# Per-unit loading and conversion of the one-hot ids: half-batch ring buffers for raw_ids and ids_wide, with the id loads re-placed in the sync queue

A Trainium2 kernel in raw Bass, reviewed for correctness before it was run.

## The reference

~~~python
import numpy as np
import jax
import jax.numpy as jnp
def _softmax(x, axis=-1):
    return jax.nn.softmax(x, axis=axis)
def _gelu(x):
    return jax.nn.gelu(x, approximate=True)
def _silu(x):
    return jax.nn.silu(x)
def _sigmoid(x):
    return jax.nn.sigmoid(x)
def _layernorm(x, axis=-1, eps=1e-05):
    m = jnp.mean(x, axis=axis, keepdims=True)
    v = jnp.var(x, axis=axis, keepdims=True)
    return (x - m) / jnp.sqrt(v + eps)
def _scatter_add(tgt, idx, src, axis=0):
    return tgt.at[idx].add(src)
def _segment_sum(src, seg, n):
    return jax.ops.segment_sum(src, seg, n)
kernel_name = 'mk_dlrm_tower_d1_rec_r8_ce2d71'
def setup_inputs(seed: int=0):
    np.random.seed(seed)
    _w = jnp.asarray
    def _rec_inputs():
        import jax
        import jax.numpy as jnp
        _tk = jax.random.key(seed)
        dense_ctx = jax.random.normal(jax.random.fold_in(_tk, 190), (512, 16), jnp.float32)
        ids = jnp.stack([jax.random.randint(jax.random.fold_in(_tk, 200 + f), (512,), 0, v, jnp.int32) for f, v in enumerate([1000, 125000, 1250, 1250, 1250, 12500, 1000, 1000, 12500, 12500, 1000, 12500, 12500, 1000, 1000, 12500, 1250, 1000, 1250, 12500, 1250, 12500, 1250, 1250, 1250, 1250, 1250])], axis=1)
        tbl_0 = 0.05 * jax.random.normal(jax.random.fold_in(_tk, 500 + 0), (1000, 128), jnp.float32)
        tbl_1 = 0.05 * jax.random.normal(jax.random.fold_in(_tk, 500 + 1), (125000, 128), jnp.float32)
        tbl_2 = 0.05 * jax.random.normal(jax.random.fold_in(_tk, 500 + 2), (1250, 128), jnp.float32)
        tbl_3 = 0.05 * jax.random.normal(jax.random.fold_in(_tk, 500 + 3), (1250, 128), jnp.float32)
        tbl_4 = 0.05 * jax.random.normal(jax.random.fold_in(_tk, 500 + 4), (1250, 128), jnp.float32)
        tbl_5 = 0.05 * jax.random.normal(jax.random.fold_in(_tk, 500 + 5), (12500, 128), jnp.float32)
        tbl_6 = 0.05 * jax.random.normal(jax.random.fold_in(_tk, 500 + 6), (1000, 128), jnp.float32)
        tbl_7 = 0.05 * jax.random.normal(jax.random.fold_in(_tk, 500 + 7), (1000, 128), jnp.float32)
        tbl_8 = 0.05 * jax.random.normal(jax.random.fold_in(_tk, 500 + 8), (12500, 128), jnp.float32)
        tbl_9 = 0.05 * jax.random.normal(jax.random.fold_in(_tk, 500 + 9), (12500, 128), jnp.float32)
        tbl_10 = 0.05 * jax.random.normal(jax.random.fold_in(_tk, 500 + 10), (1000, 128), jnp.float32)
        tbl_11 = 0.05 * jax.random.normal(jax.random.fold_in(_tk, 500 + 11), (12500, 128), jnp.float32)
        tbl_12 = 0.05 * jax.random.normal(jax.random.fold_in(_tk, 500 + 12), (12500, 128), jnp.float32)
        tbl_13 = 0.05 * jax.random.normal(jax.random.fold_in(_tk, 500 + 13), (1000, 128), jnp.float32)
        tbl_14 = 0.05 * jax.random.normal(jax.random.fold_in(_tk, 500 + 14), (1000, 128), jnp.float32)
        tbl_15 = 0.05 * jax.random.normal(jax.random.fold_in(_tk, 500 + 15), (12500, 128), jnp.float32)
        tbl_16 = 0.05 * jax.random.normal(jax.random.fold_in(_tk, 500 + 16), (1250, 128), jnp.float32)
        tbl_17 = 0.05 * jax.random.normal(jax.random.fold_in(_tk, 500 + 17), (1000, 128), jnp.float32)
        tbl_18 = 0.05 * jax.random.normal(jax.random.fold_in(_tk, 500 + 18), (1250, 128), jnp.float32)
        tbl_19 = 0.05 * jax.random.normal(jax.random.fold_in(_tk, 500 + 19), (12500, 128), jnp.float32)
        tbl_20 = 0.05 * jax.random.normal(jax.random.fold_in(_tk, 500 + 20), (1250, 128), jnp.float32)
        tbl_21 = 0.05 * jax.random.normal(jax.random.fold_in(_tk, 500 + 21), (12500, 128), jnp.float32)
        tbl_22 = 0.05 * jax.random.normal(jax.random.fold_in(_tk, 500 + 22), (1250, 128), jnp.float32)
        tbl_23 = 0.05 * jax.random.normal(jax.random.fold_in(_tk, 500 + 23), (1250, 128), jnp.float32)
        tbl_24 = 0.05 * jax.random.normal(jax.random.fold_in(_tk, 500 + 24), (1250, 128), jnp.float32)
        tbl_25 = 0.05 * jax.random.normal(jax.random.fold_in(_tk, 500 + 25), (1250, 128), jnp.float32)
        tbl_26 = 0.05 * jax.random.normal(jax.random.fold_in(_tk, 500 + 26), (1250, 128), jnp.float32)
        _rk = jax.random.fold_in(_tk, 7)
        W_top1 = 0.0521996 * jax.random.normal(jax.random.fold_in(_tk, 801), (367, 512), jnp.float32)
        W_top2 = 0.0441942 * jax.random.normal(jax.random.fold_in(_tk, 802), (512, 256), jnp.float32)
        W_top3 = 0.0625 * jax.random.normal(jax.random.fold_in(_tk, 803), (256, 1), jnp.float32)
        b_top1 = jnp.zeros((512,), jnp.float32)
        b_top2 = jnp.zeros((256,), jnp.float32)
        return (dense_ctx, ids, tbl_0, tbl_1, tbl_2, tbl_3, tbl_4, tbl_5, tbl_6, tbl_7, tbl_8, tbl_9, tbl_10, tbl_11, tbl_12, tbl_13, tbl_14, tbl_15, tbl_16, tbl_17, tbl_18, tbl_19, tbl_20, tbl_21, tbl_22, tbl_23, tbl_24, tbl_25, tbl_26, W_top1, b_top1, W_top2, b_top2, W_top3)
    dense_ctx, ids, tbl_0, tbl_1, tbl_2, tbl_3, tbl_4, tbl_5, tbl_6, tbl_7, tbl_8, tbl_9, tbl_10, tbl_11, tbl_12, tbl_13, tbl_14, tbl_15, tbl_16, tbl_17, tbl_18, tbl_19, tbl_20, tbl_21, tbl_22, tbl_23, tbl_24, tbl_25, tbl_26, W_top1, b_top1, W_top2, b_top2, W_top3 = _rec_inputs()
    def _L0_rec_setup():
        import jax, jax.numpy as jnp
        import numpy as np
        NUM_FEATURES = 27
        EMBED_DIM = 128
        BATCH = 4096
        key = jax.random.key(seed)
        inputs = jax.random.normal(key, (BATCH, NUM_FEATURES, EMBED_DIM), dtype=jnp.float32)
        return {'inputs': inputs}
    _L0_rec_all = _L0_rec_setup()
    _L0_rec_in = {k: v for k, v in _L0_rec_all.items() if k in ()}
    del _L0_rec_all
    return {'dense_ctx': dense_ctx, 'ids': ids, 'tbl_0': tbl_0, 'tbl_1': tbl_1, 'tbl_2': tbl_2, 'tbl_3': tbl_3, 'tbl_4': tbl_4, 'tbl_5': tbl_5, 'tbl_6': tbl_6, 'tbl_7': tbl_7, 'tbl_8': tbl_8, 'tbl_9': tbl_9, 'tbl_10': tbl_10, 'tbl_11': tbl_11, 'tbl_12': tbl_12, 'tbl_13': tbl_13, 'tbl_14': tbl_14, 'tbl_15': tbl_15, 'tbl_16': tbl_16, 'tbl_17': tbl_17, 'tbl_18': tbl_18, 'tbl_19': tbl_19, 'tbl_20': tbl_20, 'tbl_21': tbl_21, 'tbl_22': tbl_22, 'tbl_23': tbl_23, 'tbl_24': tbl_24, 'tbl_25': tbl_25, 'tbl_26': tbl_26, 'W_top1': W_top1, 'b_top1': b_top1, 'W_top2': W_top2, 'b_top2': b_top2, 'W_top3': W_top3}
def reference(dense_ctx, ids, tbl_0, tbl_1, tbl_2, tbl_3, tbl_4, tbl_5, tbl_6, tbl_7, tbl_8, tbl_9, tbl_10, tbl_11, tbl_12, tbl_13, tbl_14, tbl_15, tbl_16, tbl_17, tbl_18, tbl_19, tbl_20, tbl_21, tbl_22, tbl_23, tbl_24, tbl_25, tbl_26, W_top1, b_top1, W_top2, b_top2, W_top3):
    import jax
    import jax.numpy as jnp
    def _L0_rec_ref(inputs):
        import jax, jax.numpy as jnp
        import numpy as np
        NUM_FEATURES = 27
        EMBED_DIM = 128
        BATCH = 4096
        interactions = jnp.einsum('bnd,bmd->bnm', inputs, inputs)
        n = inputs.shape[1]
        i, j = jnp.triu_indices(n, k=1)
        return interactions[:, i, j]
    e = jnp.stack([tbl_0[ids[:, 0]], tbl_1[ids[:, 1]], tbl_2[ids[:, 2]], tbl_3[ids[:, 3]], tbl_4[ids[:, 4]], tbl_5[ids[:, 5]], tbl_6[ids[:, 6]], tbl_7[ids[:, 7]], tbl_8[ids[:, 8]], tbl_9[ids[:, 9]], tbl_10[ids[:, 10]], tbl_11[ids[:, 11]], tbl_12[ids[:, 12]], tbl_13[ids[:, 13]], tbl_14[ids[:, 14]], tbl_15[ids[:, 15]], tbl_16[ids[:, 16]], tbl_17[ids[:, 17]], tbl_18[ids[:, 18]], tbl_19[ids[:, 19]], tbl_20[ids[:, 20]], tbl_21[ids[:, 21]], tbl_22[ids[:, 22]], tbl_23[ids[:, 23]], tbl_24[ids[:, 24]], tbl_25[ids[:, 25]], tbl_26[ids[:, 26]]], axis=1)
    z = _L0_rec_ref(e)
    z = z.reshape(z.shape[0], -1)
    h = jnp.concatenate([z, dense_ctx], axis=1)
    h = jnp.maximum(h @ W_top1 + b_top1, 0.0)
    h = jnp.maximum(h @ W_top2 + b_top2, 0.0)
    y = h @ W_top3
    return y
_drawn_inputs = setup_inputs
def setup_inputs(seed=0):
    import zlib
    import numpy as np
    out = dict(_drawn_inputs(seed))
    spreads = {'b_top1': (0.0, 0.1), 'b_top2': (0.0, 0.1)}
    factors = {}
    for name, (base, spread) in spreads.items():
        noise = np.random.default_rng([zlib.crc32(name.encode()), seed]).standard_normal(out[name].shape)
        drawn = base * np.exp(spread * noise) if base else spread * noise
        out[name] = jnp.asarray(drawn.astype(out[name].dtype))
    for name, factor in factors.items():
        out[name] = (out[name] * factor).astype(out[name].dtype)
    return out
~~~

## The kernel before

This version passed the check below.

~~~python
import concourse.bass as bass
from concourse import mybir
from contextlib import ExitStack
VOCAB = [1000, 125000, 1250, 1250, 1250, 12500, 1000, 1000, 12500, 12500, 1000, 12500, 12500, 1000, 1000,
         12500, 1250, 1000, 1250, 12500, 1250, 12500, 1250, 1250, 1250, 1250, 1250]
NF = len(VOCAB)
P = 128
BATCH = 512
BT = BATCH // P
FP = 32
S = 4
NG = P // S
JQ = 3
NC = NF // JQ
IN = NF - 1
WIDE = (S - 1) * FP + IN
NI = [min(JQ * (c + 1) - 1, IN) for c in range(NC)]
ROW0 = [sum(NI[:c]) for c in range(NC + 1)]
ZR = ROW0[NC]
DENSE = 16
DENSE_PRODUCTS = ((0, 0), (0, 1), (1, 0), (1, 1), (0, 2), (2, 0))
H1, H2 = 512, 256
M1, M2 = H1 // P, H2 // P
KP = 125
SMALL = [f for f in range(NF) if VOCAB[f] == 1000]
LARGER = [f for f in range(NF) if VOCAB[f] == 1250][:1]
ONEHOT = SMALL + LARGER
KT = [VOCAB[f] // KP for f in ONEHOT]
NO, NO0 = len(ONEHOT), len(SMALL)
TILE0 = [sum(KT[:t]) if t < NO0 else 2 * KT[0] * (t - NO0) for t in range(NO)]
GATHER = [f for f in range(NF) if f not in ONEHOT]
ORDER = GATHER + ONEHOT[::-1]
NGA = [NF - NO0, NF - NO]
CH = 4
CHUNKS = [[list(range(a, min(a + CH, NGA[b // 2]))) for a in range(0, NGA[b // 2], CH)] for b in range(BT)]
CHUNKS[-1][-1:] = [CHUNKS[-1][-1][:-1], CHUNKS[-1][-1][-1:]]
CHUNK0 = [sum(len(CHUNKS[a]) for a in range(b)) for b in range(BT + 1)]
UNITS = [(0, t) for t in range(NO0)] + [(1, t) for t in range(NO)]
HALF = BATCH // 2
KG = 2
GROUP0 = [sum(KT[t] // KG for _, t in UNITS[:u]) for u in range(len(UNITS) + 1)]
RING = 5
WARM = 13
AHEAD = 2
SPLIT_AT = [t - AHEAD if t < NO0 else NO0 + 2 * (t - NO0) + 4 for t in range(NO)]
ROWS = 6
RAW = 3
SETS = 8
SQ = NG // SETS
EARLY = 1
ALTERNATE = NO0 + EARLY
FILL = {
    0: dict(first=(1, 1, 0), second=(1, 1, 0), layer1=(1, 1, 0), layer2=(1, 2, 0), layer3=(0, 0, 1)),
    1: dict(first=(1, 1, 0), second=(1, 1, 0), layer1=(1, 1, 0), layer2=(0, 2, 0), layer3=(0, 0, 1)),
    2: dict(first=(0, 1, 0), second=(0, 1, 0), layer1=(0, 1, 0), layer2=(0, 1, 0), layer3=(0, 2, 0)),
    3: dict(first=(0, 0, 0), second=(0, 0, 0), layer1=(0, 0, 0), layer2=(0, 0, 0), layer3=(0, 0, 0)),
}
def order():
    units = [("look_up", u, 0) for u in range(len(UNITS))]
    chunks = [[("rows", b, c) for c in range(len(CHUNKS[b]))] for b in range(BT)] + [[]]
    def take(queue, n):
        taken = queue[:n]
        del queue[:n]
        return taken
    out = take(units, 2)
    while len(units) > NO:
        out += take(units, 1) + take(chunks[0], 1)
    for _ in range(EARLY):
        out += take(units, 1) + take(chunks[0], 1)
    out += chunks[0]
    sets = [[("dots", b, h) for h in range(SETS)] for b in range(BT)] + [[]]
    for b in range(BT):
        out += sets[b]
        for stage in ("first", "second", "layer1", "layer2", "layer3"):
            n_units, n_chunks, n_sets = FILL[b][stage]
            out += take(units, n_units) + take(chunks[b + 1], n_chunks) + take(sets[b + 1], n_sets)
            out.append((stage, b, 0))
        if b == 1:
            out += units
        out += chunks[b + 1]
    return out
ORDER_OF_STAGES = order()
def count_before(kind, stage):
    return sum(x[0] == kind for x in ORDER_OF_STAGES[:ORDER_OF_STAGES.index(stage)])
def compare_ahead(stages):
    units = [x for x in stages if x[0] == "look_up"]
    out = [units[0]]
    for x in stages:
        if x[0] != "look_up":
            out.append(x)
        elif x != units[-1]:
            out.append(units[units.index(x) + 1])
    return out
def tower(nc, tables, gather_ids, onehot_ids, minus_first_rows, identity, dense_t, w_dense, w1, b1, w2, b2, w3, y):
    fp32, fp32r, fp16, i32 = mybir.dt.float32, mybir.dt.float32r, mybir.dt.float16, mybir.dt.int32
    bf16 = mybir.dt.bfloat16
    ALU = mybir.AluOpType
    ACT = mybir.ActivationFunctionType
    with ExitStack() as ctx:
        def sb(name, shape, dt):
            return ctx.enter_context(nc.sbuf_tensor(name, shape, dt))
        def sem(name):
            return ctx.enter_context(nc.semaphore(name))
        ids_sb = sb("ids_sb", [P, BT, NF], i32)
        ident = sb("ident", [P, P], fp32)
        minus_row0 = sb("minus_row0", [P, 2], fp32)
        warm = sb("warm", [P, BATCH], bf16)
        scratch = sb("scratch", [P, 1], bf16)
        w1_sb = sb("w1_sb", [ZR, JQ, H1], fp32)
        parts = sb("parts", [2 * DENSE, 3, BATCH], bf16)
        denseK = sb("denseK", [len(DENSE_PRODUCTS) * DENSE, BATCH], bf16)
        w_denseK = sb("w_denseK", [len(DENSE_PRODUCTS) * DENSE, H1], bf16)
        b1_sb = sb("b1_sb", [P, M1], fp32)
        w2_sb = sb("w2_sb", [P, M1, H2], fp32)
        b2_sb = sb("b2_sb", [P, M2], fp32)
        w3_sb = sb("w3_sb", [P, M2], fp32)
        rows = sb("rows", [P, ROWS, CH, P], fp32)
        rowsT = sb("rowsT", [P, BATCH, FP], fp32)
        raw = sb("raw", [KP, RAW, max(KT) * P], fp32)
        top = sb("top", [KP, sum(KT[:NO0]), P], fp32r)
        low = sb("low", [KP, sum(KT[:NO0]), P], fp32r)
        raw_ids = sb("raw_ids", [P, RAW, BATCH], i32)
        ids_wide = sb("ids_wide", [KP, NO, BATCH], fp16)
        hot = sb("hot", [KP, RING, KG, HALF], fp32r)
        dots = sb("dots", [WIDE, 2, NF, NG], fp32)
        dotsQ = sb("dotsQ", [JQ * NG, S, ZR], fp32)
        dotsT = sb("dotsT", [ZR, JQ, BATCH], fp32)
        dense = dotsT[0:2 * DENSE, 0, :]
        rest = dotsT[0:2 * DENSE, 1, :]
        h1 = sb("h1", [P, M1, P], fp32)
        h2 = sb("h2", [P, M2, P], fp32)
        y_sb = sb("y_sb", [1, BATCH], fp32)
        ps = ctx.enter_context(nc.psum_tensor("ps", [P, 8, 512], fp32))
        TR = [0, 1]
        DOT = [4, 5]
        Q0, Q1, Z0, Z1 = 6, 7, 2, 3
        FIRST = [(Q0, (0, 1, 2)), (Q1, (3, 4)), (Z0, (5, 6)), (Z1, (7, 8))]
        HID = [Z0, Z1, Q0, Q1]
        def acc(u):
            return ps[:, DOT[0] if u >= ALTERNATE else Q1 if u % 2 else Z1, 0:HALF]
        ids_in = sem("ids_in")
        ident_in = sem("ident_in")
        row0_in = sem("row0_in")
        raw_ids_in = [sem(f"raw_ids_in{t}") for t in range(NO)]
        mlp_in = sem("mlp_in")
        dense_in = sem("dense_in")
        parts_ready = sem("parts_ready")
        denseK_in = sem("denseK_in")
        raw_in = [sem(f"raw_in{t}") for t in range(NO)]
        rows_in = [[sem(f"rows_in{b}_{c}") for c in range(len(CHUNKS[b]))] for b in range(BT)]
        warm_ready = sem("warm_ready")
        pads_zero = sem("pads_zero")
        ids_stored = sem("ids_stored")
        top_ready = sem("top_ready")
        low_ready = sem("low_ready")
        hot_ready = sem("hot_ready")
        hot_used = sem("hot_used")
        acc_stored = sem("acc_stored")
        tr_ready = sem("tr_ready")
        tr_stored = sem("tr_stored")
        dots_ready = sem("dots_ready")
        dots_dve_stored = sem("dots_dve_stored")
        dots_act_stored = sem("dots_act_stored")
        q_ready = sem("q_ready")
        q_dve_stored = sem("q_dve_stored")
        q_act_stored = sem("q_act_stored")
        z_ready = sem("z_ready")
        z_dve_stored = sem("z_dve_stored")
        z_act_stored = sem("z_act_stored")
        h1_ready = sem("h1_ready")
        h1_dve_stored = sem("h1_dve_stored")
        h1_act_stored = sem("h1_act_stored")
        h2_ready = sem("h2_ready")
        h2_dve_stored = sem("h2_dve_stored")
        h2_act_stored = sem("h2_act_stored")
        y_ready = sem("y_ready")
        y_stored = sem("y_stored")
        y_out = sem("y_out")
        block = ctx.enter_context(nc.Block())
        @block.sync
        def _(sp):
            def load_ids(t):
                src = onehot_ids[t:t + 1, :].broadcast_to([P, BATCH])
                sp.dma_start(raw_ids[:, t % RAW, :], src).then_inc(raw_ids_in[t], 16)
            def load_table(t):
                src = tables[ONEHOT[t]].rearrange("(p k) d -> p (k d)", k=KT[t])
                for a, b in ((0, 120), (120, KP)):
                    sp.dma_start(raw[a:b, t % RAW, 0:KT[t] * P], src[a:b, :]).then_inc(raw_in[t], 16)
            sp.dma_start(ids_sb[:], gather_ids).then_inc(ids_in, 16)
            sp.dma_start(minus_row0[:], minus_first_rows).then_inc(row0_in, 16)
            load_table(0)
            for t in range(1, NO0):
                if t >= RAW:
                    sp.wait_ge(ids_stored, t - RAW + 1)
                load_ids(t)
                if t >= RAW:
                    sp.wait_ge(low_ready, t - RAW + 1)
                load_table(t)
                if t == 1:
                    sp.dma_start(ident[:], identity).then_inc(ident_in, 16)
            sp.dma_start(dotsT[0:DENSE, 0, :], dense_t).then_inc(dense_in, 16)
            sp.dma_start(dotsT[DENSE:2 * DENSE, 0, :], w_dense).then_inc(dense_in, 16)
            sp.wait_ge(acc_stored, NO0)
            for q in range(JQ):
                sp.dma_start(w1_sb[:, q, :], w1[:, q, :]).then_inc(mlp_in, 16)
            for dst, src in ((b1_sb[:], b1), (w2_sb[:], w2), (b2_sb[:], b2), (w3_sb[:], w3)):
                sp.dma_start(dst, src).then_inc(mlp_in, 16)
            sp.wait_ge(parts_ready, 4)
            for n, (a, b) in enumerate(DENSE_PRODUCTS):
                rows_n = slice(n * DENSE, (n + 1) * DENSE)
                sp.dma_start(denseK[rows_n, :], parts[0:DENSE, a, :]).then_inc(denseK_in, 16)
                sp.dma_start(w_denseK[rows_n, :], parts[DENSE:2 * DENSE, b, :]).then_inc(denseK_in, 16)
            for t in range(NO0, NO):
                sp.wait_ge(ids_stored, t - RAW + 1)
                load_ids(t)
                sp.wait_ge(low_ready, t - RAW + 1)
                load_table(t)
            sp.wait_ge(y_stored, BT)
            sp.dma_start(y, y_sb[:]).then_inc(y_out, 16)
            sp.wait_ge(y_out, 16)
        @block.gpsimd
        def _(pool):
            pool.wait_ge(ids_in, 16)
            for b in range(BT):
                for c, chunk in enumerate(CHUNKS[b]):
                    i = CHUNK0[b] + c
                    if i >= ROWS:
                        pool.wait_ge(tr_ready, i - ROWS + 1)
                    for k, n in enumerate(chunk):
                        f = ORDER[n]
                        nc.gpsimd.indirect_dma_start(
                            out=rows[:, i % ROWS, k, :], out_offset=None, in_=tables[f],
                            in_offset=bass.IndirectOffsetOnAxis(ap=ids_sb[:, b, f:f + 1], axis=0),
                        ).then_inc(rows_in[b][c], 16)
        @block.tensor
        def _(pe):
            def keep_warm(n):
                for _ in range(n):
                    nc.tensor.matmul(ps[:, DOT[0], :], warm[:, 0:P], warm[:], start=True, stop=True)
            def look_up(u):
                half, t = UNITS[u]
                if half == 0 or t >= NO0:
                    pe.wait_ge(top_ready, t + 1)
                    pe.wait_ge(low_ready, t + 1)
                if u < ALTERNATE:
                    if u >= 2:
                        pe.wait_ge(acc_stored, u - 1)
                else:
                    if u > ALTERNATE:
                        pe.wait_ge(acc_stored, u)
                    sets = count_before("dots", ("look_up", u, 0))
                    if sets:
                        pe.wait_ge(dots_dve_stored, (sets - 1) // 2 * 2 + 1)
                        pe.wait_ge(dots_act_stored, (sets - 1) // 2 * 2 + 1)
                for k in range(KT[t]):
                    i, n = GROUP0[u] + k // KG, k % KG
                    if n == 0:
                        pe.wait_ge(hot_ready, i + 1)
                    hot_k = hot[:, i % RING, n, :]
                    nc.tensor.matmul(acc(u), top[:, TILE0[t] + k, :], hot_k, start=(k == 0), stop=False)
                    last = nc.tensor.matmul(acc(u), low[:, TILE0[t] + k, :], hot_k, start=False,
                                            stop=(k == KT[t] - 1))
                    if n == KG - 1:
                        last.then_inc(hot_used, 1)
            def transpose_rows(b, c):
                i = CHUNK0[b] + c
                if i == 0:
                    pe.wait_ge(ident_in, 16)
                pe.wait_ge(rows_in[b][c], 16 * len(CHUNKS[b][c]))
                if i >= 2:
                    pe.wait_ge(tr_stored, i - 1)
                for n in range(len(CHUNKS[b][c])):
                    last = nc.tensor.transpose(ps[:, TR[i % 2], n * P:(n + 1) * P], rows[:, i % ROWS, n, :], ident[:])
                last.then_inc(tr_ready, 1)
            def multiply_rows(b, h):
                i = b * SETS + h
                if h == 0:
                    pe.wait_ge(pads_zero, 1)
                    pe.wait_ge(tr_stored, CHUNK0[b + 1])
                    pe.wait_ge(acc_stored, len(UNITS) if b >= 2 else NO0)
                units = count_before("look_up", ("dots", b, h))
                if i % 2 == 0 and units > ALTERNATE:
                    pe.wait_ge(acc_stored, units)
                if i >= 2:
                    pe.wait_ge(dots_dve_stored, i - 1)
                    pe.wait_ge(dots_act_stored, i - 1)
                for g in range(SQ):
                    at = b * P + (h * SQ + g) * S
                    four = rowsT[:, at:at + S, :]
                    out = ps[0:WIDE, DOT[i % 2], g * S * NF:(g + 1) * S * NF].rearrange("p (s j) -> p s j", s=S)
                    last = nc.tensor.matmul(out, four.rearrange("p s f -> p (s f)")[:, 0:WIDE], four[:, :, 0:NF],
                                            start=True, stop=True)
                last.then_inc(dots_ready, 1)
            def first_transposes(b):
                pe.wait_ge(dots_dve_stored, (b + 1) * SETS)
                pe.wait_ge(dots_act_stored, (b + 1) * SETS)
                if b:
                    pe.wait_ge(y_stored, b)
                for bank, sets in FIRST:
                    for n, c in enumerate(sets):
                        last = nc.tensor.transpose(ps[0:JQ * NG, bank, n * P:n * P + WIDE],
                                                   dots[:, b % 2, c * JQ:(c + 1) * JQ, :].rearrange("p q g -> p (q g)"),
                                                   ident[0:WIDE, 0:WIDE])
                    last.then_inc(q_ready, 1)
            def second_transposes(b):
                pe.wait_ge(q_dve_stored, b + 1)
                pe.wait_ge(q_act_stored, b + 1)
                for bank, pair in ((Q0, (0, 1)), (Q1, (2, 3))):
                    for n, s in enumerate(pair):
                        last = nc.tensor.transpose(ps[0:ZR, bank, n * JQ * NG:(n + 1) * JQ * NG],
                                                   dotsQ[:, s, :], ident[0:JQ * NG, 0:JQ * NG])
                    last.then_inc(z_ready, 1)
            def layer1(b):
                if b == 0:
                    pe.wait_ge(mlp_in, (JQ + 4) * 16)
                for m in range(M1):
                    for q in range(JQ):
                        if m == 0:
                            pe.wait_ge(z_dve_stored, JQ * b + q + 1)
                            pe.wait_ge(z_act_stored, JQ * b + q + 1)
                        nc.tensor.matmul(ps[:, HID[m], 0:P], w1_sb[:, q, m * P:(m + 1) * P],
                                         dotsT[:, q, b * P:(b + 1) * P], start=(q == 0), stop=False)
                    if b == 0 and m == 0:
                        pe.wait_ge(denseK_in, 2 * len(DENSE_PRODUCTS) * 16)
                    last = nc.tensor.matmul(ps[:, HID[m], 0:P], w_denseK[:, m * P:(m + 1) * P],
                                            denseK[:, b * P:(b + 1) * P], start=False, stop=True)
                    last.then_inc(h1_ready, 1)
            def layer2(b):
                seen = 0
                for m, k in ((0, 0), (0, 1), (0, 2), (1, 0), (0, 3), (1, 1), (1, 2), (1, 3)):
                    if k == seen:
                        pe.wait_ge((h1_dve_stored, h1_act_stored)[k % 2], 2 * b + k // 2 + 1)
                        seen += 1
                    last = nc.tensor.matmul(ps[:, HID[m], 0:P], w2_sb[:, k, m * P:(m + 1) * P],
                                            h1[:, k, :], start=(k == 0), stop=(k == M1 - 1))
                    if k == M1 - 1:
                        last.then_inc(h2_ready, 1)
            def layer3(b):
                for k in range(M2):
                    pe.wait_ge((h2_dve_stored, h2_act_stored)[k], b + 1)
                    last = nc.tensor.matmul(ps[0:1, Q0, 0:P], w3_sb[:, k:k + 1], h2[:, k, :],
                                            start=(k == 0), stop=(k == M2 - 1))
                last.then_inc(y_ready, 1)
            pe.wait_ge(warm_ready, 1)
            keep_warm(WARM)
            for stage, b, n in ORDER_OF_STAGES:
                if stage == "look_up":
                    look_up(b)
                elif stage == "rows":
                    transpose_rows(b, n)
                elif stage == "dots":
                    multiply_rows(b, n)
                elif stage == "first":
                    first_transposes(b)
                elif stage == "second":
                    second_transposes(b)
                elif stage == "layer1":
                    layer1(b)
                elif stage == "layer2":
                    layer2(b)
                else:
                    layer3(b)
        def store_dots(copy, b, h, lanes):
            for s in lanes:
                part = slice(s * FP, min((s + 1) * FP, WIDE))
                src = ps[part, DOT[(b * SETS + h) % 2], 0:SQ * S * NF].rearrange(
                    "p (g s j) -> p j g s", g=SQ, s=S)[:, :, :, s]
                last = copy(dots[part, b % 2, :, h * SQ:(h + 1) * SQ], src)
            return last
        def store_first(wait, copy, b, places):
            for place in places:
                bank, sets = FIRST[place]
                wait(q_ready, len(FIRST) * b + place + 1)
                for n, c in enumerate(sets):
                    src = ps[0:JQ * NG, bank, n * P:(n + 1) * P].rearrange("p (s i) -> p s i", s=S)
                    last = copy(dotsQ[:, :, ROW0[c]:ROW0[c + 1]], src[:, :, 0:NI[c]])
            return last
        def store_second(copy, b, pair, q):
            src = ps[0:ZR, (Q0, Q1)[pair], 0:2 * JQ * NG].rearrange("p (s q g) -> p q s g", s=2, q=JQ)
            dst = dotsT[0:ZR, :, b * P + pair * 2 * NG:b * P + (pair + 1) * 2 * NG]
            return copy(dst.rearrange("p q (s g) -> p q s g", s=2)[:, q], src[:, q])
        @block.scalar
        def _(act):
            def take_top(t):
                act.wait_ge(raw_in[t], 32)
                if t >= NO0:
                    act.wait_ge(hot_used, GROUP0[NO0 + 2 * (t - NO0) + 2])
                nc.scalar.copy(top[:, TILE0[t]:TILE0[t] + KT[t], :].rearrange("p k d -> p (k d)"),
                               raw[:, t % RAW, 0:KT[t] * P]).then_inc(top_ready, 1)
            def store_ids(t):
                act.wait_ge(raw_ids_in[t], 16)
                nc.scalar.activation(ids_wide[:, t, :], raw_ids[0:KP, t % RAW, :], ACT.Identity,
                                     bias=minus_row0[0:KP, t // NO0:t // NO0 + 1]).then_inc(ids_stored, 1)
            def look_up(u):
                half, t = UNITS[u]
                for t_next in range(AHEAD, NO):
                    if SPLIT_AT[t_next] == u:
                        store_ids(t_next)
                        take_top(t_next)
                act.wait_ge(hot_used, GROUP0[u + 1])
                nc.scalar.copy(rowsT[:, half * HALF:(half + 1) * HALF, NF - 1 - t], acc(u)).then_inc(acc_stored, 1)
            def store_rows(b, c):
                i = CHUNK0[b] + c
                act.wait_ge(tr_ready, i + 1)
                n, w = CHUNKS[b][c][0], len(CHUNKS[b][c])
                src = ps[:, TR[i % 2], 0:w * P].rearrange("p (f s) -> p s f", f=w)
                nc.scalar.copy(rowsT[:, b * P:(b + 1) * P, n:n + w], src).then_inc(tr_stored, 1)
            act.dma_start(raw_ids[:, 0, :], onehot_ids[0:1, :].broadcast_to([P, BATCH])).then_inc(raw_ids_in[0], 16)
            act.wait_ge(warm_ready, 1)
            nc.scalar.activation(scratch[:], warm[:, 0:1], ACT.Identity)
            act.wait_ge(row0_in, 16)
            for t in range(AHEAD):
                store_ids(t)
                take_top(t)
            for stage, b, n in ORDER_OF_STAGES:
                if stage == "look_up":
                    look_up(b)
                elif stage == "rows":
                    store_rows(b, n)
                elif stage == "dots":
                    act.wait_ge(dots_ready, b * SETS + n + 1)
                    store_dots(nc.scalar.copy, b, n, (2, 3)).then_inc(dots_act_stored, 1)
                elif stage == "first":
                    store_first(act.wait_ge, nc.scalar.copy, b, (1, 3)).then_inc(q_act_stored, 1)
                elif stage == "second":
                    act.wait_ge(z_ready, 2 * b + 2)
                    for q in range(JQ):
                        store_second(nc.scalar.copy, b, 1, q).then_inc(z_act_stored, 1)
                elif stage == "layer1":
                    for m in (1, 3):
                        act.wait_ge(h1_ready, M1 * b + m + 1)
                        nc.scalar.activation(h1[:, m, :], ps[:, HID[m], 0:P],
                                             ACT.Relu, bias=b1_sb[:, m:m + 1]).then_inc(h1_act_stored, 1)
                elif stage == "layer2":
                    act.wait_ge(h2_ready, M2 * b + 2)
                    nc.scalar.activation(h2[:, 1, :], ps[:, HID[1], 0:P],
                                         ACT.Relu, bias=b2_sb[:, 1:2]).then_inc(h2_act_stored, 1)
        @block.vector
        def _(dve):
            def take_low(t):
                dve.wait_ge(top_ready, t + 1)
                tiles = slice(TILE0[t], TILE0[t] + KT[t])
                nc.vector.tensor_tensor(low[:, tiles, :].rearrange("p k d -> p (k d)"), raw[:, t % RAW, 0:KT[t] * P],
                                        top[:, tiles, :].rearrange("p k d -> p (k d)"), ALU.subtract).then_inc(low_ready, 1)
            def split_dense(step):
                if step == 0:
                    dve.wait_ge(dense_in, 32)
                    last = nc.vector.tensor_copy(parts[:, 0, :], dense)
                else:
                    dve.wait_ge(parts_ready, step)
                if step == 1:
                    last = nc.vector.tensor_tensor(rest, dense, parts[:, 0, :], ALU.subtract)
                elif step == 2:
                    last = nc.vector.tensor_copy(parts[:, 1, :], rest)
                elif step == 3:
                    last = nc.vector.tensor_tensor(parts[:, 2, :], rest, parts[:, 1, :], ALU.subtract)
                last.then_inc(parts_ready, 1)
            def look_up(u):
                half, t = UNITS[u]
                if u >= 2 and (half == 0 or t >= NO0):
                    take_low(t)
                if half == 0 or t >= NO0:
                    dve.wait_ge(ids_stored, t + 1)
                ids = ids_wide[:, t, half * HALF:(half + 1) * HALF]
                for k in range(KT[t]):
                    i, n = GROUP0[u] + k // KG, k % KG
                    if n == 0 and i >= RING:
                        dve.wait_ge(hot_used, i - RING + 1)
                    last = nc.vector.tensor_scalar(hot[:, i % RING, n, :], ids, float(k), None,
                                                   ALU.is_equal)
                    if n == KG - 1:
                        last.then_inc(hot_ready, 1)
                if u < 2:
                    take_low(t)
            nc.vector.memset(warm[:], 0.0).then_inc(warm_ready, 1)
            nc.vector.memset(rowsT[:, :, NF:FP], 0.0).then_inc(pads_zero, 1)
            for stage, b, n in compare_ahead(ORDER_OF_STAGES):
                if stage == "look_up":
                    look_up(b)
                elif stage == "dots":
                    dve.wait_ge(dots_ready, b * SETS + n + 1)
                    store_dots(nc.vector.tensor_copy, b, n, (0, 1)).then_inc(dots_dve_stored, 1)
                    if b == 0 and n < 4:
                        split_dense(n)
                elif stage == "first":
                    store_first(dve.wait_ge, nc.vector.tensor_copy, b, (0, 2)).then_inc(q_dve_stored, 1)
                elif stage == "second":
                    dve.wait_ge(z_ready, 2 * b + 1)
                    for q in range(JQ):
                        store_second(nc.vector.tensor_copy, b, 0, q).then_inc(z_dve_stored, 1)
                elif stage == "layer1":
                    for m in (0, 2):
                        dve.wait_ge(h1_ready, M1 * b + m + 1)
                        nc.vector.tensor_scalar(h1[:, m, :], ps[:, HID[m], 0:P], b1_sb[:, m:m + 1], 0.0,
                                                ALU.add, ALU.max).then_inc(h1_dve_stored, 1)
                elif stage == "layer2":
                    dve.wait_ge(h2_ready, M2 * b + 1)
                    nc.vector.tensor_scalar(h2[:, 0, :], ps[:, HID[0], 0:P],
                                            b2_sb[:, 0:1], 0.0, ALU.add, ALU.max).then_inc(h2_dve_stored, 1)
                elif stage == "layer3":
                    dve.wait_ge(y_ready, b + 1)
                    nc.vector.tensor_copy(y_sb[:, b * P:(b + 1) * P], ps[0:1, Q0, 0:P]).then_inc(y_stored, 1)
def kernel(**inputs):
    import numpy as np
    import concourse.bacc as bacc
    from concourse.bass_utils import run_bass_kernel_spmd
    ids = np.asarray(inputs["ids"]).reshape(BT, S, NG, NF).transpose(2, 1, 0, 3).reshape(P, BT, NF)
    onehot_ids = ids[:, :, ONEHOT].transpose(2, 1, 0).reshape(NO, BATCH)
    w_top1 = np.asarray(inputs["W_top1"])
    w1 = np.zeros((ZR, JQ, H1), w_top1.dtype)
    for j in range(1, NF):
        for i in range(j):
            a, c = sorted((ORDER[i], ORDER[j]))
            w1[ROW0[j // JQ] + i, j % JQ] = w_top1[a * NF - a * (a + 1) // 2 + c - a - 1]
    args = {
        "gather_ids": ids,
        "onehot_ids": onehot_ids,
        "identity": np.eye(P, dtype=np.float32),
        "minus_first_rows": -np.outer(np.arange(P), (KT[0], KT[-1])).astype(np.float32),
        "dense_t": np.asarray(inputs["dense_ctx"]).T,
        "w_dense": w_top1[NF * (NF - 1) // 2:],
        "w1": w1,
        "b1": np.asarray(inputs["b_top1"]).reshape(M1, P).T,
        "w2": np.asarray(inputs["W_top2"]).reshape(M1, P, H2).transpose(1, 0, 2),
        "b2": np.asarray(inputs["b_top2"]).reshape(M2, P).T,
        "w3": np.asarray(inputs["W_top3"]).reshape(M2, P).T,
    }
    nc = bacc.Bacc("TRN2", target_bir_lowering=False, num_devices=1)
    arrays = {}
    def dram(name, a):
        arrays[name] = np.ascontiguousarray(a)
        return nc.dram_tensor(name, arrays[name].shape, mybir.dt.from_np(arrays[name].dtype), kind="ExternalInput").ap()
    tables = [dram(f"tbl_{f}", inputs[f"tbl_{f}"]) for f in range(NF)]
    args = {name: dram(name, a) for name, a in args.items()}
    y = nc.dram_tensor("y", (1, BATCH), mybir.dt.float32, kind="ExternalOutput").ap()
    tower(nc, tables, y=y, **args)
    r = run_bass_kernel_spmd(nc, [arrays], core_ids=[0])
    return r.results[0]["y"].reshape(BATCH, 1)
~~~

## The change

The ids for the one-hot look-ups used to be loaded and converted once per table for the whole batch, and all converted rows were kept in SBUF. This version handles them once per look-up unit, half a batch at a time, through a five-slot `raw_ids` ring and a three-slot `ids_wide` ring. ScalarE converts the ids for unit `u + AHEAD` at the start of unit `u`, and the sync queue spreads the id loads among the table, weight and dense loads. This saves SBUF and makes each load and conversion smaller.

~~~diff
--- before.py
+++ after.py
@@ -44,8 +44,10 @@
 AHEAD = 2
 SPLIT_AT = [t - AHEAD if t < NO0 else NO0 + 2 * (t - NO0) + 4 for t in range(NO)]
 ROWS = 6
 RAW = 3
+RAW_IDS = 5
+LATE_IDS = 13
 SETS = 8
 SQ = NG // SETS
 EARLY = 1
 ALTERNATE = NO0 + EARLY
@@ -118,10 +120,10 @@
         rowsT = sb("rowsT", [P, BATCH, FP], fp32)
         raw = sb("raw", [KP, RAW, max(KT) * P], fp32)
         top = sb("top", [KP, sum(KT[:NO0]), P], fp32r)
         low = sb("low", [KP, sum(KT[:NO0]), P], fp32r)
-        raw_ids = sb("raw_ids", [P, RAW, BATCH], i32)
-        ids_wide = sb("ids_wide", [KP, NO, BATCH], fp16)
+        raw_ids = sb("raw_ids", [P, RAW_IDS, HALF], i32)
+        ids_wide = sb("ids_wide", [KP, AHEAD + 1, HALF], fp16)
         hot = sb("hot", [KP, RING, KG, HALF], fp32r)
         dots = sb("dots", [WIDE, 2, NF, NG], fp32)
         dotsQ = sb("dotsQ", [JQ * NG, S, ZR], fp32)
         dotsT = sb("dotsT", [ZR, JQ, BATCH], fp32)
@@ -140,9 +142,9 @@
             return ps[:, DOT[0] if u >= ALTERNATE else Q1 if u % 2 else Z1, 0:HALF]
         ids_in = sem("ids_in")
         ident_in = sem("ident_in")
         row0_in = sem("row0_in")
-        raw_ids_in = [sem(f"raw_ids_in{t}") for t in range(NO)]
+        raw_ids_in = [sem(f"raw_ids_in{u}") for u in range(len(UNITS))]
         mlp_in = sem("mlp_in")
         dense_in = sem("dense_in")
         parts_ready = sem("parts_ready")
         denseK_in = sem("denseK_in")
@@ -175,33 +177,39 @@
         h2_act_stored = sem("h2_act_stored")
         y_ready = sem("y_ready")
         y_stored = sem("y_stored")
         y_out = sem("y_out")
+        def unit_ids(u):
+            half, t = UNITS[u]
+            return onehot_ids[t:t + 1, half * HALF:(half + 1) * HALF].broadcast_to([P, HALF])
         block = ctx.enter_context(nc.Block())
         @block.sync
         def _(sp):
-            def load_ids(t):
-                src = onehot_ids[t:t + 1, :].broadcast_to([P, BATCH])
-                sp.dma_start(raw_ids[:, t % RAW, :], src).then_inc(raw_ids_in[t], 16)
+            def load_ids(u):
+                if u >= RAW_IDS:
+                    sp.wait_ge(ids_stored, u - RAW_IDS + 1)
+                sp.dma_start(raw_ids[:, u % RAW_IDS, :], unit_ids(u)).then_inc(raw_ids_in[u], 16)
             def load_table(t):
                 src = tables[ONEHOT[t]].rearrange("(p k) d -> p (k d)", k=KT[t])
                 for a, b in ((0, 120), (120, KP)):
                     sp.dma_start(raw[a:b, t % RAW, 0:KT[t] * P], src[a:b, :]).then_inc(raw_in[t], 16)
             sp.dma_start(ids_sb[:], gather_ids).then_inc(ids_in, 16)
             sp.dma_start(minus_row0[:], minus_first_rows).then_inc(row0_in, 16)
             load_table(0)
             for t in range(1, NO0):
-                if t >= RAW:
-                    sp.wait_ge(ids_stored, t - RAW + 1)
                 load_ids(t)
                 if t >= RAW:
                     sp.wait_ge(low_ready, t - RAW + 1)
                 load_table(t)
                 if t == 1:
                     sp.dma_start(ident[:], identity).then_inc(ident_in, 16)
             sp.dma_start(dotsT[0:DENSE, 0, :], dense_t).then_inc(dense_in, 16)
             sp.dma_start(dotsT[DENSE:2 * DENSE, 0, :], w_dense).then_inc(dense_in, 16)
+            for u in range(NO0, ALTERNATE):
+                load_ids(u)
             sp.wait_ge(acc_stored, NO0)
+            for u in range(ALTERNATE, LATE_IDS):
+                load_ids(u)
             for q in range(JQ):
                 sp.dma_start(w1_sb[:, q, :], w1[:, q, :]).then_inc(mlp_in, 16)
             for dst, src in ((b1_sb[:], b1), (w2_sb[:], w2), (b2_sb[:], b2), (w3_sb[:], w3)):
                 sp.dma_start(dst, src).then_inc(mlp_in, 16)
@@ -210,12 +218,12 @@
                 rows_n = slice(n * DENSE, (n + 1) * DENSE)
                 sp.dma_start(denseK[rows_n, :], parts[0:DENSE, a, :]).then_inc(denseK_in, 16)
                 sp.dma_start(w_denseK[rows_n, :], parts[DENSE:2 * DENSE, b, :]).then_inc(denseK_in, 16)
             for t in range(NO0, NO):
-                sp.wait_ge(ids_stored, t - RAW + 1)
-                load_ids(t)
                 sp.wait_ge(low_ready, t - RAW + 1)
                 load_table(t)
+            for u in range(LATE_IDS, len(UNITS)):
+                load_ids(u)
             sp.wait_ge(y_stored, BT)
             sp.dma_start(y, y_sb[:]).then_inc(y_out, 16)
             sp.wait_ge(y_out, 16)
         @block.gpsimd
@@ -386,17 +394,21 @@
                 if t >= NO0:
                     act.wait_ge(hot_used, GROUP0[NO0 + 2 * (t - NO0) + 2])
                 nc.scalar.copy(top[:, TILE0[t]:TILE0[t] + KT[t], :].rearrange("p k d -> p (k d)"),
                                raw[:, t % RAW, 0:KT[t] * P]).then_inc(top_ready, 1)
-            def store_ids(t):
-                act.wait_ge(raw_ids_in[t], 16)
-                nc.scalar.activation(ids_wide[:, t, :], raw_ids[0:KP, t % RAW, :], ACT.Identity,
-                                     bias=minus_row0[0:KP, t // NO0:t // NO0 + 1]).then_inc(ids_stored, 1)
+            def store_ids(u):
+                act.wait_ge(raw_ids_in[u], 16)
+                if u > AHEAD:
+                    act.wait_ge(hot_ready, GROUP0[u - AHEAD])
+                larger = UNITS[u][1] // NO0
+                nc.scalar.activation(ids_wide[:, u % (AHEAD + 1), :], raw_ids[0:KP, u % RAW_IDS, :], ACT.Identity,
+                                     bias=minus_row0[0:KP, larger:larger + 1]).then_inc(ids_stored, 1)
             def look_up(u):
                 half, t = UNITS[u]
+                if u + AHEAD < len(UNITS):
+                    store_ids(u + AHEAD)
                 for t_next in range(AHEAD, NO):
                     if SPLIT_AT[t_next] == u:
-                        store_ids(t_next)
                         take_top(t_next)
                 act.wait_ge(hot_used, GROUP0[u + 1])
                 nc.scalar.copy(rowsT[:, half * HALF:(half + 1) * HALF, NF - 1 - t], acc(u)).then_inc(acc_stored, 1)
             def store_rows(b, c):
@@ -404,9 +416,9 @@
                 act.wait_ge(tr_ready, i + 1)
                 n, w = CHUNKS[b][c][0], len(CHUNKS[b][c])
                 src = ps[:, TR[i % 2], 0:w * P].rearrange("p (f s) -> p s f", f=w)
                 nc.scalar.copy(rowsT[:, b * P:(b + 1) * P, n:n + w], src).then_inc(tr_stored, 1)
-            act.dma_start(raw_ids[:, 0, :], onehot_ids[0:1, :].broadcast_to([P, BATCH])).then_inc(raw_ids_in[0], 16)
+            act.dma_start(raw_ids[:, 0, :], unit_ids(0)).then_inc(raw_ids_in[0], 16)
             act.wait_ge(warm_ready, 1)
             nc.scalar.activation(scratch[:], warm[:, 0:1], ACT.Identity)
             act.wait_ge(row0_in, 16)
             for t in range(AHEAD):
@@ -458,11 +470,10 @@
             def look_up(u):
                 half, t = UNITS[u]
                 if u >= 2 and (half == 0 or t >= NO0):
                     take_low(t)
-                if half == 0 or t >= NO0:
-                    dve.wait_ge(ids_stored, t + 1)
-                ids = ids_wide[:, t, half * HALF:(half + 1) * HALF]
+                dve.wait_ge(ids_stored, u + 1)
+                ids = ids_wide[:, u % (AHEAD + 1), :]
                 for k in range(KT[t]):
                     i, n = GROUP0[u] + k // KG, k % KG
                     if n == 0 and i >= RING:
                         dve.wait_ge(hot_used, i - RING + 1)
~~~

## The check

The check is the build for the chip, then a run in the instruction-level simulator with its race detector on. The run must end, and the outputs must be finite and agree with the reference within bounds. The ways it can end:

A. it passes
B. a data race: two accesses to the same memory (SBUF, PSUM or DRAM) that nothing orders, a PSUM bank conflict among them
C. a semaphore race: a wait that different increments can meet, or an increment or clear that is not ordered with a wait and can change what the wait sees
D. deadlock or hang: instructions wait on each other for ever, whether the build finds the cycle, the simulator stops, or the run times out
E. NaN or inf turns up in an output or on the way
F. wrong values: finite, but they differ from the reference by more than the check allows
G. a read of memory that was never written or still holds another tile's data, or an access out of bounds
H. the build refuses the kernel: no space, an operand or instruction that the hardware rules do not allow, or a check of the builder such as low-precision accumulation
I. the chip stops the program with an error

## The review, before the run

Constants first. Seven features have a vocabulary of 1000, so `NO0` = 7, `NO` = 8 and `UNITS` has 15 entries. `GROUP0[u]` = 4u up to u = 14, and `GROUP0[15]` = 61. `EARLY` = 1 gives `ALTERNATE` = 8; `AHEAD` = 2, `RAW_IDS` = 5, `LATE_IDS` = 13.

**raw_ids ring.** DMA writes slot `u % 5` and ScalarE reads it in `store_ids(u)`. Reuse is guarded by `sp.wait_ge(ids_stored, u - RAW_IDS + 1)`. For u = 5 that is 1, meaning `store_ids(0)` has finished. Each unit has its own `raw_ids_in[u]`, so no two transfers share a count. Safe.

**ids_wide ring.** Slot `u % 3` was last read by the compares of unit u-3, which end at `hot_ready` = `GROUP0[u-2]`. `act.wait_ge(hot_ready, GROUP0[u - AHEAD])` is exactly that, and it starts at u = 3, the first reuse. VectorE waits `ids_stored >= u + 1`, and the increments come in unit order. Safe.

**Values.** `larger = UNITS[u][1] // NO0` is 1 only for t = 7, so it picks the right bias column. `unit_ids` slices the same half that the compare expects. The tile shapes shrink, and seven more semaphores stay under the 256 on the core, of which some are reserved. Nothing here should trouble the build.

**Order of waits between the sync queue and ScalarE.** This deserves the least trust, because id loads sit on both sides of an existing wait. The sync queue runs:

- `load_ids(1)` to `load_ids(6)` with the tables;
- `for u in range(NO0, ALTERNATE)`, which is only u = 7;
- `sp.wait_ge(acc_stored, NO0)`, that is `acc_stored >= 7`;
- `for u in range(ALTERNATE, LATE_IDS)`, u = 8 to 12.

ScalarE's `look_up(u)` first runs `store_ids(u + AHEAD)`. Only at its end does it copy the accumulator with `.then_inc(acc_stored, 1)`. No other instruction increments `acc_stored`.

Trip by trip:

- u = 0 to 4 convert ids 2 to 6. Their loads wait only on `ids_stored` up to 2 and `low_ready` up to 3. Units 0 to 2 on VectorE supply the latter, from tops that ScalarE has already taken.
- u = 5 converts ids 7. That load needs `ids_stored >= 3`, met in `look_up(0)`. After this unit `acc_stored` = 6.
- u = 6 calls `store_ids(8)`, which executes `act.wait_ge(raw_ids_in[8], 16)`. `load_ids(8)` lies behind `acc_stored >= 7`, and the seventh increment is the copy at the end of this same `look_up(6)`.

ScalarE therefore waits for a DMA that the sync queue has not issued, and the sync queue waits for a ScalarE copy that stands later in ScalarE's program. The Trainium skill (DMA: Bandwidth & Descriptors) says a DMA's semaphore wait happens on the issuing sequencer before dispatch, so the load cannot start early. The explicit engine blocks give no reordering either.

No other engine breaks the cycle. TensorE can finish unit 6's matmuls, but the result is never copied out. VectorE can finish unit 7's compares only as far as the `hot` ring allows, and unit 8 needs `ids_stored >= 9`, which never comes. The old version had no such edge: it had converted all seven small tables' ids by `look_up(4)`, and its only late conversion was at unit 11.

**Later loads.** Ids 13 and 14, needed at units 11 and 12, follow `parts_ready >= 4` and `low_ready >= 5`. Both are met in batch block 0 or earlier, so they would be fine if the run got there.

**Races before the stall.** The first ring reuses are all ordered as shown above, so nothing should be reported sooner.

Chances: A 2, B 1, C 1, D 94, E 0, F 1, G 0, H 1, I 0.

Forecast: D

## The result

The version deadlocked.

~~~text
DeadlockException: Deadlock detected!
simulate(): machine quiescent with 5 timeline(s) still parked — deadlock:
  core 0 I-1359: parked on SemWait { wait: SyncWait { sync_type: semaphore, id: 111, ant_name: Some("raw_ids_in8"), wait_mode: sem_ge_imm, wait_value: Some(16), wait_reg: None }, receive_overhead_ns: 4 }
  core 0 I-1712: parked on SemWait { wait: SyncWait { sync_type: semaphore, id: 153, ant_name: Some("ids_stored"), wait_mode: sem_ge_imm, wait_value: Some(9), wait_reg: None }, receive_overhead_ns: 11 }
  core 0 I-268: parked on SemWait { wait: SyncWait { sync_type: semaphore, id: 159, ant_name: Some("tr_ready"), wait_mode: sem_ge_imm, wait_value: Some(6), wait_reg: None }, receive_overhead_ns: 8 }
  core 0 I-605: parked on SemWait { wait: SyncWait { sync_type: semaphore, id: 160, ant_name: Some("tr_stored"), wait_mode: sem_ge_imm, wait_value: Some(5), wait_reg: None }, receive_overhead_ns: 12 }
  core 0 I-86: parked on SemWait { wait: SyncWait { sync_type: semaphore, id: 158, ant_name: Some("acc_stored"), wait_mode: sem_ge_imm, wait_value: Some(7), wait_reg: None }, receive_overhead_ns: 0 }
  Core 0: ACT waits for SP, SP waits for ACT.
  Core 0: ACT is stuck at I-1359 (EventSemaphore, just before kernel.py:403): raw_ids_in8 (Sem111) is 0 and must be >= 16. SP I-87 (DMACopy, kernel.py:190) would add 16, but comes 1 instruction after I-86, where SP is stuck.
  Core 0: SP is stuck at I-86 (EventSemaphore, just before kernel.py:190): acc_stored (Sem158) is 6 and must be >= 7. ACT I-1362 (TensorCopy, kernel.py:413) would add 1, but comes 2 instructions after I-1359, where ACT is stuck; 8 more instructions would add to it.
  Core 0: PE is stuck at I-605 (EventSemaphore, just before kernel.py:299): tr_stored (Sem160) is 4 and must be >= 5. ACT I-1364 (TensorCopy, kernel.py:419) would add 1, but comes 3 instructions after I-1359, where ACT is stuck; 16 more instructions would add to it.
  Core 0: PL is stuck at I-268 (RegisterMove, just before kernel.py:239): tr_ready (Sem159) is 5 and must be >= 6. PE I-677 (Matmult, kernel.py:281) would add 1, but comes 60 instructions after I-605, where PE is stuck; 15 more instructions would add to it.
  Core 0: DVE is stuck at I-1712 (EventSemaphore, just before kernel.py:480): ids_stored (Sem153) is 8 and must be >= 9. ACT I-1360 (Activation, kernel.py:403) would add 1, but comes 1 instruction after I-1359, where ACT is stuck; 6 more instructions would add to it.
~~~

## The repair

A later version passed the same check. Against the failing version:

~~~diff
--- before.py
+++ after.py
@@ -204,10 +204,10 @@
                     sp.dma_start(ident[:], identity).then_inc(ident_in, 16)
             sp.dma_start(dotsT[0:DENSE, 0, :], dense_t).then_inc(dense_in, 16)
             sp.dma_start(dotsT[DENSE:2 * DENSE, 0, :], w_dense).then_inc(dense_in, 16)
-            for u in range(NO0, ALTERNATE):
+            for u in range(NO0, NO0 + AHEAD):
                 load_ids(u)
             sp.wait_ge(acc_stored, NO0)
-            for u in range(ALTERNATE, LATE_IDS):
+            for u in range(NO0 + AHEAD, LATE_IDS):
                 load_ids(u)
             for q in range(JQ):
                 sp.dma_start(w1_sb[:, q, :], w1[:, q, :]).then_inc(mlp_in, 16)
~~~

## Why

The fault is where the sync queue's id loads are split around an older wait:

- `for u in range(NO0, ALTERNATE):` loads only u = 7.
- `sp.wait_ge(acc_stored, NO0)` needs seven stored accumulators.
- `for u in range(ALTERNATE, LATE_IDS):` starts with u = 8.

In the sync program, the load of ids 8 therefore comes after the wait for `acc_stored >= 7`.

ScalarE's program has the opposite order. `look_up(u)` first calls `store_ids(u + AHEAD)`, which begins with `act.wait_ge(raw_ids_in[u], 16)`. Only at its end does it copy the accumulator with `.then_inc(acc_stored, 1)`. In `look_up(6)` the wait for ids 8 comes before the seventh copy. Each queue waits for something the other places later.

The counts match the tool message:

- `look_up(0)` to `look_up(5)` finish, so `acc_stored` is 6, and SP is "stuck at I-86".
- ScalarE converted ids 0 and 1 in its prologue and ids 2 to 7 in those six units, so `ids_stored` is 8.
- ScalarE then stops on `raw_ids_in8`, which is 0, because SP I-87 comes one instruction after I-86.

The other three engines are victims:

- VectorE runs one unit ahead through `compare_ahead`. It stands at unit 8, whose `dve.wait_ge(ids_stored, u + 1)` asks for 9.
- Batch block 0 has 20 gathered features, so five chunks and `CHUNK0[1]` = 5. TensorE has passed units 6 and 7 and the transposes of all five chunks (`tr_ready` = 5). It waits in `multiply_rows(0, 0)` at `pe.wait_ge(tr_stored, CHUNK0[b + 1])`. The fifth store stands behind `look_up(6)` in ScalarE's program.
- GpSimd waits for `tr_ready >= 6` before it reuses a `rows` slot. TensorE cannot reach the sixth transposed chunk.

The repair changes the first loop to `range(NO0, NO0 + AHEAD)`, so ids 7 and 8 are both loaded before the `acc_stored` wait. The load of ids 8 has one wait of its own, `ids_stored >= 4`, which `store_ids(3)` meets in `look_up(1)`. ScalarE can then finish `look_up(6)`, make the seventh copy and release the sync queue.

The bound is exact. The copy of unit N-1 stands behind the conversion of ids N-1+`AHEAD`, so a wait for N copies needs ids 0 to N-1+`AHEAD` loaded first. With N = 7 that is ids 0 to 8. Ids 9 may follow the wait, because they are first needed in `look_up(7)`.

This removes the cycle; it does not hide a message. The second changed line starts the later loop at `NO0 + AHEAD`, so that ids 8 are not loaded twice. It does not itself break the cycle. The repair leaves both rings, their guards and `LATE_IDS` unchanged, and the repaired version passed, so they were not a further failure under this check.

Loading ids 8 before the wait is what matters. Deleting the `acc_stored` wait should also break this cycle (not run), and the evidence does not show what else that wait serves.

## On a chip

It would very probably hang on a chip too, because both queues run in program order and each semaphore's increment stands behind the other's wait. The Trainium skill (Debugging Trainium Hangs) lists an unsatisfiable set of semaphore waits among the causes of a kernel hang; no chip run is shown.

## The review in hindsight

The review found the fault. The deciding step was to write both programs in order at u = 6: "`load_ids(8)` lies behind `acc_stored >= 7`, and the seventh increment is the copy at the end of this same `look_up(6)`". The tool names the same pair, and the predicted stop of VectorE at `ids_stored >= 9` also appears.

One small understatement: the review lets TensorE "finish unit 6's matmuls" and does not say whether VectorE ends unit 7's compares. In the run TensorE also finished unit 7, whose accumulator wait, `acc_stored >= 6`, was met. VectorE had finished unit 7's compares, because the matmuls of unit 6 free the `hot` slots they need. The review did not trace TensorE to its stop at the first `multiply_rows`. Neither point touches the cycle.

## What to carry to other kernels

When a load moves behind an existing wait in a DMA queue, find the instruction that meets the wait and list what its engine must pass first. If that list includes the moved load, the kernel deadlocks, even when every ring guard is right.

When a consumer takes in input u + k before it makes result u, a wait for N of its results needs N + k inputs issued before it, or all of them if there are fewer. Check that bound with the real constants, since one unit short is enough.
